# A change to a kernel

A Trainium2 kernel in Tile. Each change is traced through the code before it is run; then its result is given, and at the end why.

## The inputs

From the reference program:

~~~python
kernel_name = 'mk_cond_seq_d2_seqx_r2_d6ee20'
~~~

The reference program's inputs, by name, type and shape:

~~~text
x: float32 [4, 1024, 512]
cond_1024: float32 [4, 512]
mask_BxSxSx11_ik0: int32 [4, 1024, 1024, 11]
L0_cond_W_self: float32 [512, 1024]
L0_cond_b_self: float32 [512]
L0_cond_w_bias: float32 [11]
L0_cond_b_bias: float32 []
L0_cond_Wq: float32 [2, 512, 512]
L0_cond_bq: float32 [2, 512]
L0_cond_Wk: float32 [2, 512, 512]
L0_cond_bk: float32 [2, 512]
L0_cond_Wout: float32 [2, 16, 32, 512]
L0_cond_bout: float32 [2, 512]
L1_cond_W_mod: float32 [512, 3072]
L1_cond_b_mod: float32 [3072]
L1_cond_W_qkv: float32 [512, 3072]
L1_cond_W_out: float32 [1024, 512]
L1_cond_b_out: float32 [512]
L1_cond_W1: float32 [512, 2048]
L1_cond_b1: float32 [2048]
L1_cond_W2: float32 [2048, 512]
L1_cond_b2: float32 [512]
~~~

## The kernel

This version passes the check below. Parts that the changes do not touch are left out, as marked.

~~~python
from contextlib import ExitStack
import numpy as np
import concourse.bacc as bacc
import concourse.bass as bass
import concourse.tile as tile
from concourse import mybir
from concourse._compat import with_exitstack
from concourse.bass_utils import run_bass_kernel_spmd
from concourse.masks import make_identity
F32 = mybir.dt.float32
I32 = mybir.dt.int32
AF = mybir.ActivationFunctionType
ALU = mybir.AluOpType
AX = mybir.AxisListType
PSUM = bass.MemoryType.PSUM
P = 128
S = 1024
F = 512
FC = F // P
NT = S // P
GH, GD, NG, NL = 16, 32, 20, 11
GHC = P // GD
GCH = GH // GHC
NEG = 9000000000000000.0
H, D = 16, 64
INNER = H * D
MLP = 2048
MC = MLP // P
NGRP = 4
EPS = 1e-05
# ... lines 31 to 57 left out
):
    nc = tc.nc
    B = cond.shape[0]
    NTA = B * NT
    KV = B * NG
    def row(ap):
        return ap.unsqueeze(0)
    def evac(k, o, i):
        if k % 2 == 0:
            nc.scalar.copy(o, i)
        else:
            nc.vector.tensor_copy(o, i)
    cst = ctx.enter_context(tc.tile_pool(name="cst", bufs=1))
    ident = cst.tile([P, P], F32, name="ident")
    make_identity(nc, ident)
    eps = cst.tile([P, 1], F32, name="eps")
    nc.vector.memset(eps, EPS)
    def one_hot(k, b):
        return ident[32 * k : 32 * k + B, 32 * k + b : 32 * k + b + 1].to_broadcast([B, P])
    N_VEC = FC + 2 * FC + 2 * FC + MC + 6 * FC
    V_SELF, V_K, V_Q, V_1, V_MOD = 0, FC, 3 * FC, 5 * FC, 5 * FC + MC
    vecs = cst.tile([P, N_VEC], F32, name="vecs")
    modT = cst.tile([P, 4 * FC, B], F32, name="modT")
    SH_A, SC_A, SH_M, SC_M = 0, FC, 2 * FC, 3 * FC
    gates = cst.tile([P, F], F32, name="gates")
    mv1 = cst.tile([P, NTA, 2], F32, name="mv1")
    mv2 = cst.tile([P, NTA, 2], F32, name="mv2")
    rs1 = cst.tile([P, NTA], F32, name="rs1")
    rs2 = cst.tile([P, NTA], F32, name="rs2")
    def statistics(xt, mv, pool):
        st = pool.tile([P, 6], F32, name="st", tag="st", bufs=2)
        nc.vector.bn_stats(st, xt)
        nc.vector.bn_aggr(mv, st)
    def rstd(rs, mv, a, b):
        nc.scalar.activation(rs[:, a:b], mv[:, a:b, 1], AF.Sqrt, bias=eps)
        nc.vector.reciprocal(rs[:, a:b], rs[:, a:b])
    def spread(k, b, pg):
        nc.tensor.matmul(pg, lhsT=one_hot(k, b), rhs=gates[32 * k : 32 * k + B, :], start=True, stop=True)
        return pg
    x1d = [tc.dram_tile([P, F], F32, name=f"x1d{i}") for i in range(NTA)]
    x2d = [tc.dram_tile([P, F], F32, name=f"x2d{i}") for i in range(NTA)]
    with ExitStack() as gctx:
        KC0 = GH * 2 * NG // P
        HF = GH * NG
        gp = gctx.enter_context(tc.tile_pool(name="gp", bufs=1))
        kp = gp.tile([P, B, FC, 2 * HF], F32, name="kp")
        qbB = gp.tile([P, B, 2 * HF], F32, name="qbB")
        vb = gp.tile([P, B, KC0, P], F32, name="vb")
        qrB = gp.tile([P, B, F], F32, name="qrB")
        bsB = gp.tile([P, F], F32, name="bsB")
        wx = gp.tile([P, FC, F], F32, name="wx")
        scT = gp.tile([P, FC, 32], F32, name="scT")
        wb = gp.tile([P, NL], F32, name="wb")
        bb = gp.tile([P, 1], F32, name="bb")
        bmB = gp.tile([P, F], F32, name="bmB")
        boB = gp.tile([P, F], F32, name="boB")
        with ExitStack() as sctx:
            sp = sctx.enter_context(tc.tile_pool(name="sp", bufs=1))
            sps = sctx.enter_context(tc.tile_pool(name="sps", bufs=4, space=PSUM))
            mps = sctx.enter_context(tc.tile_pool(name="mps", bufs=2, space=PSUM))
            vcq = sp.tile([KV, 2 * F], F32, name="vcq")
            cnd = sp.tile([B, F], F32, name="cnd")
# ... lines 120 to 124 left out
            wq_in = sp.tile([P, FC, F], F32, name="wq_in")
            for t, src in ((wx, w_selfT[:F]), (wq_in, w_selfT[F:])):
                nc.sync.dma_start(t, src.rearrange("(c p) f -> p c f", p=P))
            rows = sp.tile([N_VEC, P], F32, name="rows")
# ... lines 129 to 137 left out
            for d in range(2):
                for src in (gwkT, gwq, gwoT):
                    t = sp.tile([P, FC, F], F32, name=f"w{d}", tag=f"w{len(ws)}")
                    nc.sync.dma_start(t, src[d].rearrange("(c p) f -> p c f", p=P))
                    ws.append(t)
            gboB = sp.tile([KV, 2, F], F32, name="gboB")
# ... lines 144 to 148 left out
            pv = sps.tile([P, F], F32, name="pv", tag="s")
            nc.tensor.transpose(pv[:, :N_VEC], rows, ident[:N_VEC, :N_VEC])
            nc.vector.tensor_copy(vecs, pv[:, :N_VEC])
            silu = sp.tile([B, F], F32, name="silu")
            nc.scalar.activation(silu, cnd, AF.Silu)
            condT = sp.tile([P, FC, B], F32, name="condT")
            nc.vector.memset(scT, 0.0)
            for t, src in ((condT, cnd), (scT[:, :, :B], silu)):
                pc = sps.tile([P, FC, B], F32, name="pc", tag="s")
# ... lines 158 to 160 left out
            pq = sps.tile([P, F], F32, name="pq", tag="s")
# ... lines 162 to 165 left out
            qrows = sp.tile([B, F], F32, name="qrows")
            nc.vector.tensor_copy(qrows, pq[:B])
            for b in range(B):
                pr = sps.tile([P, F], F32, name="pr", tag="s")
                nc.tensor.matmul(pr, lhsT=one_hot(0, b), rhs=qrows, start=True, stop=True)
                evac(b, qrB[:, b, :], pr)
            nz = sp.tile([KV, 1], F32, name="nz")
# ... lines 173 to 175 left out
            vcqT = sp.tile([P, 2 * FC, KV], F32, name="vcqT")
            for h in range(2):
                pt = sps.tile([P, FC, P], F32, name="pt", tag="s")
# ... lines 179 to 182 left out
            sfT = sp.tile([P, FC, KV], F32, name="sfT")
            for c in range(FC):
                pf = sps.tile([P, F], F32, name="pf", tag="s")
# ... lines 186 to 197 left out
            spr = sp.tile([KV, B, 2, GH, 2, NG], F32, name="spr")
# ... lines 199 to 205 left out
            own = sp.tile([P, KC0, GHC, GD], F32, name="own")
# ... lines 207 to 220 left out
            for d in range(2):
                wk, wq, wo = ws[3 * d : 3 * d + 3]
                pk = sps.tile([P, GCH, KV], F32, name="pk", tag="s")
# ... lines 224 to 232 left out
                po = sps.tile([P, F], F32, name="pvr", tag="s")
# ... lines 234 to 237 left out
                v = sp.tile([KV, F], F32, name="vrow", tag="vrow", bufs=2)
                nc.vector.tensor_tensor(v, po[:KV], gboB[:, d, :], ALU.add)
                vrow.append(v)
                kh = sp.tile([P, GCH, KV], F32, name="kh", tag="kh", bufs=2)
# ... lines 242 to 247 left out
                kbd = sp.tile([P, GCH, B, GHC, NG], F32, name="kbd", tag="kbd", bufs=2)
# ... lines 249 to 254 left out
                def placed(t, c):
                    return t.rearrange("p b (h d m) -> p b h d m", d=2, m=NG)[:, :, c * GHC : (c + 1) * GHC, d, :]
                for c in range(GCH):
                    flat = kbd[:, c].rearrange("p b h m -> p (b h m)")
                    for f in range(FC):
                        pw = sps.tile([P, B, GHC, NG], F32, name="pw", tag="s")
# ... lines 261 to 268 left out
                    pb = sps.tile([P, B, GHC, NG], F32, name="pb", tag="s")
# ... lines 270 to 277 left out
            for b in range(B):
                pv2 = mps.tile([P, KC0, P], F32, name="pv2", tag="m")
# ... lines 280 to 289 left out
        rp = ctx.enter_context(tc.tile_pool(name="rp", bufs=1, side="right", reuse_waits="tile"))
        qp = ctx.enter_context(tc.tile_pool(name="qp", bufs=1, side="right", reuse_waits="tile"))
        VB = 4
        xl, hT, wqk, wv, qT, kT, w1g, part = {}, {}, {}, {}, {}, {}, {}, {}
        NORM = ((x1d, mv1, rs1, SH_A, SC_A), (x2d, mv2, rs2, SH_M, SC_M))
        def norm_load(st, k):
            for i in range(k * VB, (k + 1) * VB):
                t = rp.tile([P, F], F32, name="xl", tag="xl", bufs=VB)
                nc.sync.dma_start(t, NORM[st][0][i])
                xl[st, i] = t
        def norm_row(st, i):
            _, mv, rs, _, _ = NORM[st]
            nc.vector.tensor_scalar(
                xl[st, i], xl[st, i], mv[:, i, 0:1], rs[:, i : i + 1], ALU.subtract, ALU.mult
            )
        def norm_rows(st, k):
            for i in range(k * VB, (k + 1) * VB):
                norm_row(st, i)
        def norm_T(st, k, c, bank, on_act=True):
# ... lines 309 to 312 left out
            elif c == 0:
                hT[st, k] = rp.tile([P, FC, VB * P], F32, name="hT", tag="hT", bufs=2)
# ... lines 315 to 324 left out
        def load_w(held, key, tag, src, cols):
            t = rp.tile([P, FC, 2, P], F32, name=tag, tag=tag, bufs=1 if tag == "wv" else 2)
            for k, col in enumerate(cols):
                nc.sync.dma_start(t[:, :, k, :], src[:, col : col + P].rearrange("(c p) f -> p c f", p=P))
            held[key] = t
        def load_qk(b, gp):
            load_w(wqk, (b, gp), "wqk", w_qkv, (gp * P, INNER + gp * P))
        def load_v(b, g):
            col = 2 * INNER + g * 2 * P
            load_w(wv, (b, g), "wv", w_qkv, (col, col + P))
        def load_w1(i, tag):
            load_w(w1g, i, tag, w1, (i * P, MLP // 2 + i * P))
        def mm_qk(b, gp, k, n, half, bank):
            held = (qT, kT)[k]
            if (b, gp) not in held:
                held[b, gp] = qp.tile([P, S], F32, name="qk"[k] + "T", tag="qk"[k] + "T", bufs=2)
# ... lines 341 to 357 left out
        HB = F // 2
        def sums_a(e, o, a11, a12, a21, a22):
            e.tensor_tensor(o[0], a21, a22, ALU.add)
            e.tensor_tensor(o[1], o[0], a11, ALU.subtract)
            e.tensor_tensor(a21, a11, a21, ALU.subtract)
            e.tensor_tensor(o[2], a12, o[1], ALU.subtract)
        def sums_b(e, o, b11, b12, b21, b22):
            e.tensor_tensor(o[0], b12, b11, ALU.subtract)
            e.tensor_tensor(o[1], b22, o[0], ALU.subtract)
            e.tensor_tensor(b12, b22, b12, ALU.subtract)
            e.tensor_tensor(o[2], b21, o[1], ALU.subtract)
        def seven(get, short, lhs, rhs, nk, room, done, nq=2, view=lambda t: t):
# ... lines 370 to 372 left out
            def product(t, which, fresh=False):
                for q in range(nq):
                    for k in range(nk):
                        nc.tensor.matmul(
                            t[:, q * width : (q + 1) * width],
                            lhsT=lhs(which, q, k),
                            rhs=rhs(which, q, k),
                            start=(fresh and q == 0 and k == 0),
                            stop=(k == nk - 1),
                            skip_group_check=True,
                        )
            def keep_c():
                s5.append(short())
                nc.scalar.copy(s5[0], c)
            def start_d():
                nc.vector.tensor_tensor(d, b, s5[0], ALU.add)
            def last():
                s6 = room()
                nc.vector.tensor_tensor(s6, view(b), view(s5[0]), ALU.add)
                done(1, 1, s6)
            return {
                "a": (lambda: product(a, 0, True), lambda: nc.scalar.copy(b, a)),
                "c": (lambda: product(c, 4, True), keep_c),
                "b": (lambda: product(b, 5), start_d),
                "a2": (lambda: product(a, 1), lambda: done(0, 0, a)),
                "b2": (lambda: product(b, 6), last),
                "d": (lambda: product(d, 2), lambda: done(0, 1, d)),
                "b3": (lambda: product(b, 3), lambda: done(1, 0, b)),
            }
        def with_four(**kw):
            parts = seven(**kw)
            def step(n):
                for f in parts[n]:
                    f()
            return [lambda n=n: step(n) for n in ("a", "c", "b", "a2", "b2", "d", "b3")]
        later = []
        def with_two(**kw):
            parts = seven(**kw)
            def step(names, order):
                for n in names:
                    parts[n][0]()
                later.extend(parts[n][1] for n in order)
            return [
                lambda names=names, order=order: step(names, order)
                for names, order in (("ca", "ca"), (("b", "a2"), ("a2", "b")), (("b2", "d"), ("b2", "d")), (("b3",), ("b3",)))
            ]
        ex, tx = {}, {}
        PIECE = {0: (0, 0), 1: (0, 1), 3: (1, 1), 6: (1, 0)}
        SUM_A, SUM_B = {4: 0, 5: 1, 2: 2}, {4: 0, 5: 1, 3: 2}
        def weight_sums(e, key, w, home):
            ex[key] = home()
            o = [ex[key][:, k * HB : (k + 1) * HB].rearrange("p (c f) -> p c f", c=2) for k in range(3)]
            sums_a(e, o, w[:, :2, 0, :], w[:, 2:, 0, :], w[:, :2, 1, :], w[:, 2:, 1, :])
        def of_weights(key, w, which, c):
            if which in SUM_A:
                at = SUM_A[which] * HB + c * P
                return ex[key][:, at : at + P]
            h, f = PIECE[which]
            return w[:, 2 * f + c, h, :]
        def row_sums(b):
            tx[b] = xp.tile([P, 6, F], F32, name="tx", tag="tx")
# ... lines 434 to 436 left out
            def one():
                nc.vector.tensor_tensor(o[0], b12, b11, ALU.subtract)
                nc.vector.tensor_tensor(o[1], b22, o[0], ALU.subtract)
            def two(k, e=nc.gpsimd):
                if k == 0:
                    e.tensor_tensor(b12, b22, b12, ALU.subtract)
                else:
                    e.tensor_tensor(o[2], b21, o[1], ALU.subtract)
            return one, two
        def of_rows(b, which, c):
            if which in SUM_B:
                return tx[b][:, 2 * SUM_B[which] + c, :]
            f, r = {0: (0, 0), 1: (1, 0), 2: (1, 1), 6: (0, 1)}[which]
            return hT[0, 2 * b + r][:, 2 * f + c, :]
        hs, hx = {}, {}
        def mlp_rows():
            h = hT[1, 0]
            if "mlp" not in tx:
                tx["mlp"] = xp.tile([P, 6, F], F32, name="tx", tag="tx")
            o = [tx["mlp"][:, k, :].rearrange("p (c r) -> p c r", c=2) for k in range(3)]
            sums_b(nc.gpsimd, o, h[:, :2, :HB], h[:, :2, HB:], h[:, 2:, :HB], h[:, 2:, HB:])
        def mlp_weights(e, i, home):
            weight_sums(e, i, w1g[i], home)
        def up_lhs(p):
            return lambda which, q, c: of_weights(2 * p + q, w1g[2 * p + q], which, c)
        def up_rhs(which, q, c):
            if which in SUM_B:
                return tx["mlp"][:, SUM_B[which], c * HB : (c + 1) * HB]
            f, r = {0: (0, 0), 1: (1, 0), 2: (1, 1), 6: (0, 1)}[which]
            return hT[1, 0][:, 2 * f + c, r * HB : (r + 1) * HB]
        def hidden(p, i, j):
            k = 2 * (2 * j + i)
            return hs[p][:, k : k + 2, :].rearrange("p q r -> p (q r)")
        def gelu(p, i, j, t):
            o = hidden(p, i, j)
            for q in (1, 0):
                m = i * MC // 2 + 2 * p + q
                cols = slice(q * HB, (q + 1) * HB)
                nc.scalar.activation(o[:, cols], t[:, cols], AF.Gelu, bias=vecs[:, V_1 + m : V_1 + m + 1])
        def up_sums(p):
            h = [hs[p][:, 2 * k : 2 * k + 2, :] for k in range(4)]
            sums_a(nc.vector, [hx[p][:, k] for k in range(3)], *h)
        ctx.enter_context(tc.manual_schedule())
        wp = gctx.enter_context(tc.tile_pool(name="wp", bufs=2, reuse_waits="tile"))
        ps = gctx.enter_context(tc.tile_pool(name="ps", bufs=1, space=PSUM))
        xs, adjs, xT, nzs, pfs, pas, sf, sfT2, msk, wts, att_t, softs = ({} for _ in range(12))
        def g_load(i):
            xs[i] = wp.tile([P, F], F32, name="xs", tag="xs", bufs=7)
            nc.sync.dma_start(xs[i], x[i * P : (i + 1) * P, :])
            adjs[i] = wp.tile([P, 2, NG * NL], I32, name="a", tag="a", bufs=2)
            for d in range(2):
                nc.sync.dma_start(adjs[i][:, d, :], adj[d, i * P : (i + 1) * P, :])
        def g_sum(i):
            nzs[i] = wp.tile([P, 1], F32, name="nz", tag="nz", bufs=4)
            junk = wp.tile([P, F], F32, name="junk", tag="junk", bufs=1)
            nc.scalar.activation(junk, xs[i], AF.Copy, accum_out=nzs[i])
        def opened(t):
            nc.tensor.matmul(t, lhsT=ident, rhs=wx[:, 0, : t.shape[-1]], start=True, stop=True)
        def g_start(i):
            pfs[i] = ps.tile([P, F], F32, name="pf", tag="pf", bufs=2)
            if i < 2:
                opened(pfs[i])
            nz = nzs.pop(i)
            nc.vector.tensor_scalar(nz, nz, 0.0, None, ALU.not_equal)
            nc.vector.scalar_tensor_tensor(pfs[i], qrB[:, i // NT, :], nz, bsB, ALU.mult, ALU.add)
        def g_startscores(i):
            pas[i] = ps.tile([P, 2, F], F32, name="pa", tag="pa")
            if i == 0:
                for n in range(2):
                    opened(pas[i][:, n, :])
            nc.scalar.copy(pas[i][:, :, :HF], qbB[:, i // NT, :].rearrange("p (n k) -> p n k", n=2))
        def g_xT(i):
            pt = ps.tile([P, FC, P], F32, name="pt", tag="tr")
            for c in range(FC):
                nc.tensor.transpose(pt[:, c, :], xs[i][:, c * P : (c + 1) * P], ident)
            xT[i] = wp.tile([P, FC, P], F32, name="xT", tag="xT")
            nc.scalar.copy(xT[i], pt)
        def g_self(i):
            for c in range(FC):
                nc.tensor.matmul(
                    pfs[i], lhsT=xT[i][:, c, :], rhs=wx[:, c, :], start=False, stop=(c == FC - 1),
                    skip_group_check=True,
                )
            del xT[i]
        def g_selfout(i):
            sf[i] = wp.tile([P, F], F32, name="sf", tag="sf", bufs=4)
            nc.scalar.copy(sf[i], pfs.pop(i))
        def g_selfT(i):
            pt = ps.tile([P, FC, P], F32, name="pt2", tag="tr")
            for c in range(FC):
                nc.tensor.transpose(pt[:, c, :], sf[i][:, c * P : (c + 1) * P], ident)
            sfT2[i] = wp.tile([P, FC, P], F32, name="sfT2", tag="sfT2", bufs=1)
            nc.scalar.copy(sfT2[i], pt)
        def g_mask1(i):
            af = wp.tile([P, 2 * NG, NL], F32, name="af", tag="af", bufs=1)
            nc.gpsimd.tensor_copy(af.rearrange("p m l -> p (m l)"), adjs.pop(i).rearrange("p d k -> p (d k)"))
            ab = wp.tile([P, 2 * NG, NL], F32, name="ab", tag="ab", bufs=1)
            nc.gpsimd.tensor_tensor(ab, af, wb.unsqueeze(1).to_broadcast([P, 2 * NG, NL]), ALU.mult)
            msk[i] = af, ab
        def g_mask2(i):
            af, ab = msk[i]
            on, add, mul = (wp.tile([P, 2 * NG], F32, name=n, tag=n) for n in ("on", "add", "mul"))
            nc.vector.tensor_reduce(on, af, axis=AX.X, op=ALU.add)
            nc.vector.tensor_reduce(add, ab, axis=AX.X, op=ALU.add)
            nc.vector.tensor_scalar(mul, on, 0.0, float(1.0 / np.sqrt(GD)), ALU.is_gt, ALU.mult)
            nc.vector.tensor_scalar(on, on, 0.0, -NEG, ALU.is_le, ALU.mult)
            nc.vector.scalar_tensor_tensor(add, add, bb, on, ALU.add, ALU.add)
            msk[i] = mul, add
# ... lines 545 to 557 left out
        def g_soft1(i):
            t = wp.tile([P, GH, 2 * NG], F32, name="t", tag="t", bufs=1)
            half = [P, 2, GH // 2, 2 * NG]
            nc.vector.tensor_tensor(
                t.rearrange("p (n h) k -> p n h k", n=2),
                pas.pop(i)[:, :, :HF].rearrange("p n (h k) -> p n h k", k=2 * NG),
                msk[i][0].unsqueeze(1).unsqueeze(1).to_broadcast(half),
                ALU.mult,
            )
            softs[i] = t
        def g_soft2(i):
            t = softs[i]
            nc.gpsimd.tensor_tensor(t, t, msk.pop(i)[1].unsqueeze(1).to_broadcast([P, GH, 2 * NG]), ALU.add)
        flat = [P, 2 * GH, NG]
        def g_soft3(i):
            mx = wp.tile([P, 2 * GH], F32, name="mx", tag="mx")
            tm = softs[i].rearrange("p h (d m) -> p (h d) m", d=2)
            nc.vector.tensor_reduce(mx, tm, axis=AX.X, op=ALU.max)
            nc.vector.tensor_tensor(tm, tm, mx.unsqueeze(2).to_broadcast(flat), ALU.subtract)
        def g_soft4(i):
            nc.scalar.activation(softs[i], softs[i], AF.Exp)
        def g_soft5(i):
            sm = wp.tile([P, 2 * GH], F32, name="sm2", tag="sm2")
            tm = softs.pop(i).rearrange("p h (d m) -> p (h d) m", d=2)
            nc.vector.tensor_reduce(sm, tm, axis=AX.X, op=ALU.add)
            nc.vector.reciprocal(sm, sm)
            wts[i] = wp.tile([P, 2 * GH, NG], F32, name="wts", tag="wts", bufs=1)
            nc.gpsimd.tensor_tensor(wts[i], tm, sm.unsqueeze(2).to_broadcast(flat), ALU.mult)
        def g_weightsT(i):
            att_t[i] = wp.tile([P, KC0, P], F32, name="wT", tag="wT", bufs=1)
            w = wts.pop(i).rearrange("p h m -> p (h m)")
            pt = ps.tile([P, KC0, P], F32, name="pt3", tag="wt")
            for k in range(KC0):
                nc.tensor.transpose(pt[:, k, :], w[:, k * P : (k + 1) * P], ident)
            nc.scalar.copy(att_t[i], pt)
        pos = {}
        def g_startattend(i):
            pos[i] = ps.tile([P, F], F32, name="po", tag="po")
            if i == 0:
                opened(pos[i])
            nc.scalar.copy(pos[i], sf.pop(i))
        def g_attend(i):
            for k in range(KC0):
                at = k * 3 * GD
                nc.tensor.matmul(
                    pos[i][:, at : at + P],
                    lhsT=att_t[i][:, k, :],
                    rhs=vb[:, i // NT, k, :],
                    start=False,
                    stop=(k == KC0 - 1),
                    skip_group_check=True,
                )
            del att_t[i]
        def g_rows(i):
            nc.vector.scalar_tensor_tensor(xs[i], pos.pop(i), 0.0, xs[i], ALU.max, ALU.add)
            nc.sync.dma_start(x1d[i], xs[i])
        mods = {}
        CW = F // 2
        def g_modload(r):
            kind, half = divmod(r, 2)
            if r == 2:
                for k, (at, bias) in enumerate(((2 * F, b_out), (5 * F, b2))):
                    nc.sync.dma_start(bmB[64 * k : 64 * (k + 1)], row(b_mod[at : at + F]).broadcast_to([64, F]))
                    nc.sync.dma_start(boB[64 * k + 32 : 64 * k + 64], row(bias).broadcast_to([32, F]))
            mods[r] = wp.tile([P, FC, 4, CW], F32, name="wm", tag="wm", bufs=1)
            for k, blk in enumerate(((0, 1, 3, 4), (2, 5))[kind]):
                at = blk * F + half * CW
                nc.sync.dma_start(mods[r][:, :, k, :], w_mod[:, at : at + CW].rearrange("(c p) f -> p c f", p=P))
        def g_mod(r):
            kind, half = divmod(r, 2)
            pm = ps.tile([P, F], F32, name="pm", tag="tr")
# ... lines 629 to 644 left out
            mrow = wp.tile([P, F], F32, name="mrow", tag="junk", bufs=1)
            nc.scalar.copy(mrow[:, :CW], pm[:, :CW])
            pt = ps.tile([P, 2, 4, 32], F32, name="ptm", tag="tr")
# ... lines 648 to 657 left out
        def do(f, i):
            if 0 <= i < NTA:
                f(i)
        def bank_l0(name):
            return ps.tile([P, F], F32, name=name, tag="tr")
        def bank_pf(name):
            return ps.tile([P, F], F32, name=name, tag="pf", bufs=2)
        todo = [(0, 0, k, n, half, bank_pf) for k in range(2) for n in range(2) for half in range(2)]
        def ahead(n):
            for _ in range(n):
                mm_qk(*todo.pop(0))
# ... lines 669 to 716 left out
    xp = ctx.enter_context(tc.tile_pool(name="xp", bufs=1, side="right", reuse_waits="tile"))
    vp = ctx.enter_context(tc.tile_pool(name="vp", bufs=1, side="right", reuse_waits="tile"))
    octx = ctx.enter_context(ExitStack())
    op_ = octx.enter_context(tc.tile_pool(name="op", bufs=1, side="right", reuse_waits="tile"))
    pctx = ctx.enter_context(ExitStack())
    ps = pctx.enter_context(tc.tile_pool(name="ps2", bufs=1, space=PSUM))
    with ExitStack() as actx:
        ap_ = actx.enter_context(tc.tile_pool(name="ap", bufs=1, reuse_waits="tile"))
        MM = dict(tag="mm", bufs=2)
        q1, q2 = (ps.tile([P, F], F32, name=n, tag=n) for n in ("q1", "q2"))
        two_banks = {"ma": q2, "mb": q1, "mc": q1, "md": q2}
        NP = 2 * NGRP
        GW = 2 * P
        U = 32
        KC = S // P
        QB = 256
        QT = QB // P
        NB = S // QB
        wout, gate = {}, {}
        vt, oT, xr, wn, wd, wT = {}, {}, {}, {}, {}, {}
        def bank(name):
            return ps.tile([P, F], F32, name=name, **MM)
        def load_out(b, g):
            t = op_.tile([P, 2, F], F32, name="wout", tag="wout", bufs=2)
            nc.sync.dma_start(t, w_out[g * GW : (g + 1) * GW, :].rearrange("(c p) f -> p c f", p=P))
            wout[b, g] = t
        def gate_out(b, g):
            t = wout[b, g]
            for p in range(2):
                nc.gpsimd.tensor_tensor(t[:, p, :], t[:, p, :], gate[b][0], ALU.mult)
        def load_rows(b, n):
            t = op_.tile([P, F], F32, name="xr", tag="xr", bufs=NT)
            nc.sync.dma_start(t, x1d[b * NT + n])
            xr[b, n] = t
        def gate_rows(b, n):
            nc.gpsimd.tensor_tensor(xr[b, n], xr[b, n], gate[b][1], ALU.add)
        def gates_of(b):
            got = []
            for k in range(2):
                t = op_.tile([P, F], F32, name=f"gate{k}", tag=f"gate{k}")
                nc.scalar.copy(t, spread(k, b, bank("pg")))
                got.append(t)
            gate[b] = got
        def short():
            return op_.tile([P, F], F32, name="s", tag="s", bufs=2)
        def home_ex():
            return xp.tile([P, 3 * HB], F32, name="ex", tag="ex", bufs=2)
        def qk_sums(b, gp):
            weight_sums(nc.gpsimd, ("qk", b, gp), wqk[b, gp], home_ex)
        def v_sums(b, g):
            weight_sums(nc.gpsimd, ("v", b, g), wv[b, g], home_ex)
        def keys_of(t):
            return t.rearrange("p (m k c) -> p m k c", c=4, k=32)
        def keys_at(b, gp, j):
            return kT[b, gp].rearrange("p (c m k) -> p m k c", c=4, m=NT)[:, 4 * j : 4 * j + 4]
        def qk_steps(b, gp):
            def room():
                return keys_at(b, gp, 1)
            def done(i, j, t):
                for k, held in enumerate((qT, kT)):
                    if (b, gp) not in held:
                        held[b, gp] = qp.tile([P, S], F32, name="qk"[k] + "T", tag="qk"[k] + "T", bufs=2)
                if i == 0:
                    nc.scalar.mul(qT[b, gp][:, j * F : (j + 1) * F], t, float(D**-0.5))
                elif j == 0:
                    nc.scalar.copy(keys_at(b, gp, 0), keys_of(t))
# ... lines 783 to 787 left out
        def v_steps(b, g):
            def at(i, j):
                if (b, g) not in vt:
                    vt[b, g] = vp.tile([P, NT, GW], F32, name="v", tag="v", bufs=2)
                return vt[b, g][:, VB * j : VB * (j + 1), i * P : (i + 1) * P]
            def rows_of(t):
                return t.rearrange("p (n f) -> p n f", n=VB)
            def done(i, j, t):
                if (i, j) != (1, 1):
                    nc.scalar.copy(at(i, j), rows_of(t))
# ... lines 798 to 802 left out
        def attend(b, gp, k):
            po = ps.tile([P, QB], F32, name="pav", **MM)
# ... lines 805 to 815 left out
            if k == 0:
                oT[b, gp] = op_.tile([P, S], F32, name="oT", tag="oT", bufs=3)
# ... lines 818 to 821 left out
        def project(b, g, n):
            po = ps.tile([P, F], F32, name="pout", **MM)
# ... lines 824 to 837 left out
        def scores(b, gp, t):
            sc = [ps.tile([P, S], F32, name="psc", tag="sc", bufs=2) for _ in range(2)]
# ... lines 840 to 850 left out
        def largest(sc):
            mx = ap_.tile([P, 1], F32, name="mx", tag="mx", bufs=4)
            nc.vector.tensor_reduce(mx, sc, axis=AX.X, op=ALU.max, negate=True)
            return mx
        def weights(sc, mx):
            w = ap_.tile([P, S], F32, name="w", tag="w", bufs=4)
            sm = ap_.tile([P, 1], F32, name="sm", tag="sm", bufs=4)
            nc.scalar.activation(w, sc, AF.Exp, bias=mx, accum_out=sm)
            return w, sm
        def scaled(j, w, sm):
            nc.vector.reciprocal(sm, sm)
            if j == 0:
                nc.scalar.mul(w, w, sm)
            else:
                nc.gpsimd.tensor_scalar(w, w, sm, None, ALU.mult)
        def turn(b, gp, t, j):
            k, at = divmod(t, QT)
            if at == 0:
                wd[j] = ap_.tile([P, 4 * KC, QT, U], F32, name="wd", tag=f"wd{j}", bufs=1 + j)
                if j == 0:
                    wT[b, gp, k] = ap_.tile([P, 2, 4, KC, QT * U], F32, name="wT", tag="wT", bufs=2)
            nc.vector.transpose(wd[j][:, :, at, :], wn.pop((b, gp, t, j)).rearrange("p (m k) -> p m k", k=U))
            if at == QT - 1:
                flat = wd[j].rearrange("p m t q -> p (m t q)")
                for u in range(4):
                    nc.sync.dma_start(
                        wT[b, gp, k][:, j, u].rearrange("p m q -> p (m q)"), flat[U * u : U * (u + 1), :]
                    )
        def home_q(tag):
            return lambda: qp.tile([P, S], F32, name="ex", tag=tag, bufs=2)
        def home_v():
            return vp.tile([P, NT, GW], F32, name="hs", tag="v", bufs=2)
        def halves():
            two = [ps.tile([P, S], F32, name="up", tag="sc", bufs=2) for _ in range(2)]
            return {n: two[k // 2][:, k % 2 * F : (k % 2 + 1) * F] for k, n in enumerate(("ma", "mb", "mc", "md"))}
        fill = []
        NS = B * NP * NT
        LAG = 4
        chain = []
        def add(lo, hi, units, place, f, *args):
            fill.append((lo, hi, units, place, lambda: f(*args)))
        def add_steps(lo, hi, units, steps):
            for k, f in enumerate(steps):
                chain.append(len(fill))
                add(lo + k, hi + k, units * (1 if k == 3 else 2), 2, f)
        ORDER = (
            ("qk", 0, -5, -5, -11, -8), ("v", 0, -1, 0, -12, -6), ("qk", 1, 2, 3, -5, -2),
            ("qk", 2, 8, 11, 2, 5), ("v", 1, 9, 16, 4, 6), ("qk", 3, 16, 19, 10, 13),
            ("qk", 4, 24, 27, 18, 21), ("v", 2, 25, 31, 20, 22), ("qk", 5, 32, 35, 26, 29),
            ("qk", 6, 40, 43, 34, 37), ("v", 3, 40, 47, 35, 38), ("qk", 7, 48, 48, 42, 45),
        )
        for b in range(B):
            s0 = b * NP * NT
            for kind, n, lo, hi, ld, sm in ORDER:
                if b == 0 and lo < 8:
                    if (kind, n) == ("qk", 0):
                        continue
                    lo, hi, sm = (0, 0, -1) if kind == "v" else (4, 4, 1)
                units, load, sums, steps = (
                    (1, load_qk, qk_sums, qk_steps) if kind == "qk" else (1.05, load_v, v_sums, v_steps)
                )
                if b > 0 or lo >= 8:
                    add(s0 + ld, s0 + ld, 0, 0, load, b, n)
                add(s0 + sm, s0 + sm, 0, 4, sums, b, n)
                add_steps(s0 + lo, s0 + hi, units, steps(b, n))
            for gp in range(NP):
                g, p = divmod(gp, 2)
                at = s0 + gp * NT
                if gp == 0 and b > 0:
                    for h, (ld, rws, tr) in enumerate(
                        ((-16, (-15, -14, -14, -13), -12), (-10, (-9, -9, -8, -8), -7))
                    ):
                        add(at + ld, at + ld, 0, 0, norm_load, 0, 2 * b + h)
                        for n, rw in enumerate(rws):
                            add(at + rw, at + rw, 0, 4, norm_row, 0, (2 * b + h) * VB + n)
# ... lines 926 to 931 left out
                for k in range(NB):
                    lo = at + QT * k + LAG
                    add(lo, lo + (lo < NS - 8), 2, 1, attend, b, gp, k)
                if p == 1:
                    for n in range(NT):
                        lo = at + QT * (NB - 1) + LAG + (3 if g == 0 else 2)
                        add(lo, lo + 7, 1, 2, project, b, g, n)
                if gp == 0:
                    lo = max(at - 3, 0)
                    add(lo, lo, 0.5, 2, gates_of, b)
                    for n in range(NT):
                        lo = at + (1 + n if b == 0 else 13 + n // 2)
                        add(lo, lo, 0, 0, load_rows, b, n)
                        add(lo + 1, lo + 1, 0, 4, gate_rows, b, n)
                if p == 0:
                    add(at + 8, at + 8, 0, 0, load_out, b, g)
                    add(at + 9, at + 9, 0, 4, gate_out, b, g)
        add(3, 3, 0, 4, rstd, rs1, mv1, NT, NTA)
        add(NS - 20, NS - 20, 0, 4, rstd, rs2, mv2, 0, 3 * NT)
        add(NS - 16, NS - 16, 0, 0, norm_load, 1, 0)
        for n in range(VB):
            add(NS - 15 + n, NS - 15 + n, 0, 4, norm_row, 1, n)
        for c in range(FC):
            add(NS - 11 + c // 2, NS - 11 + c // 2, 0.4, 3, norm_T, 1, 0, c, bank)
        def put_w1(i, t):
            w1g[i] = t
            for k in range(2):
                col = k * MLP // 2 + i * P
                nc.sync.dma_start(t[:, :, k, :], w1[:, col : col + P].rearrange("(c p) f -> p c f", p=P))
        def put_w1_rows():
            t = rp.tile([P, FC, VB * P], F32, name="w1h", tag="hT", bufs=2)
            for k in range(2):
                put_w1(3 + k, t[:, :, k * HB : (k + 1) * HB].rearrange("p c (k f) -> p c k f", k=2))
        for i in range(3):
            add(NS - 12 + i, NS - 12 + i, 0, 0, load_w1, i, "wqk" if i < 2 else "wv")
        add(NS - 7, NS - 7, 0, 0, put_w1_rows)
        add(NS - 8, NS - 8, 0, 4, mlp_rows)
        for i in range(4):
            at = NS - (10, 9, 6, 5)[i]
            add(at, at, 0, 4, mlp_weights, nc.gpsimd, i, home_ex if i < 2 else home_q("qk"[i - 2] + "T"))
        def room0():
            hs[0] = hs.get(0) or home_v()
            return hidden(0, 1, 1)
        def done0(i, j, t):
            hs[0] = hs.get(0) or home_v()
            if (i, j) != (1, 1):
                nc.scalar.copy(hidden(0, i, j), t)
# ... lines 979 to 982 left out
        where = [f[0] for f in fill]
        inside = set(chain)
        def load_of(ks):
            used = {}
            for k in ks:
                used[where[k]] = used.get(where[k], 0) + fill[k][2]
            return used
        def order_chain():
            used = load_of(k for k in range(len(fill)) if k not in inside)
            best = {0: (0, ())}
            for s in range(-8, NS):
                new = {}
                for n, (cost, at) in best.items():
                    load = used.get(s, 0)
                    for m in range(2):
                        if m > 0:
                            if n + m > len(chain) or not fill[chain[n + m - 1]][0] <= s <= fill[chain[n + m - 1]][1]:
                                break
                            load += fill[chain[n + m - 1]][2]
                        if n + m < len(chain) and fill[chain[n + m]][1] <= s:
                            continue
                        c = cost + load * load
                        if n + m not in new or c < new[n + m][0]:
                            new[n + m] = c, (at, (s,) * m)
                best = new
            at = best[len(chain)][1]
            slots = []
            while at:
                at, part_ = at
                slots.append(part_)
            for k, s in zip(chain, [s for part_ in reversed(slots) for s in part_]):
                where[k] = s
        def order_others():
            used = load_of(range(len(fill)))
            moved = True
            while moved:
                moved = False
                for k, (lo, hi, units, _, _) in enumerate(fill):
                    if k in inside:
                        continue
                    to = min(range(lo, hi + 1), key=lambda s: used.get(s, 0) - (units if s == where[k] else 0))
                    if used.get(to, 0) + units < used[where[k]] - 1e-9:
                        used[where[k]] -= units
                        used[to] = used.get(to, 0) + units
                        where[k] = to
                        moved = True
        for _ in range(4):
            order_chain()
            order_others()
        kinds = {}
        for k, f in enumerate(fill):
            if k not in inside:
                kinds.setdefault((f[0], f[1], f[2], f[3]), []).append(k)
        for ks in kinds.values():
            for k, w in zip(ks, sorted(where[k] for k in ks)):
                where[k] = w
        def emit(a, b):
            for s in range(a, b):
                for _, k in sorted((f[3], k) for k, f in enumerate(fill) if where[k] == s):
                    fill[k][4]()
        first_sums, more_sums = row_sums(0)
# ... lines 1044 to 1047 left out
        before = None
        for s in range(NS + 1):
# ... lines 1050 to 1064 left out
            if s < NS:
# ... lines 1066 to 1068 left out
                before = now
            if s < NS:
                emit(s, s + 1)
        sc_banks = halves()
        late = []
        second = with_four(
            get=sc_banks.get, short=short, lhs=up_lhs(1), rhs=up_rhs, nk=2, room=short,
            done=lambda i, j, t: late.append((i, j, t)),
        )
        for k in (0, 3):
            second[k]()
        for i in (5, 6):
            t = home_q("qk"[i - 5] + "T")()
            put_w1(i, t.rearrange("p (c k f) -> p c k f", c=FC, k=2))
        for i in range(2):
            for j in range(2):
                gelu(0, i, j, hidden(0, i, j))
        emit(NS, NS + 2)
        for k in (1, 2, 4, 5, 6):
            second[k]()
        emit(NS + 2, NS + 4)
        hs[1] = home_v()
        for i, j, t in late:
            gelu(1, i, j, t)
    with ExitStack() as mctx:
        mp = mctx.enter_context(tc.tile_pool(name="mp", bufs=1, reuse_waits="tile"))
        hs[2] = mp.tile([P, NT, HB], F32, name="hs2")
        hs[3] = mp.tile([P, NT, HB], F32, name="hs3")
        put_w1(7, mp.tile([P, FC, 2, P], F32, name="w1_7"))
        for i in range(4, MC // 2):
            mlp_weights(nc.vector, i, lambda: mp.tile([P, 3 * HB], F32, name="ex", tag="ex", bufs=4))
        emit(NS + 4, NS + 24)
        octx.close()
        pctx.close()
        mp2 = mctx.enter_context(tc.tile_pool(name="mp2", bufs=1, reuse_waits="tile"))
        ps = mctx.enter_context(tc.tile_pool(name="ps3", bufs=1, space=PSUM))
        w2s = [mp2.tile([P, 4, F], F32, name=f"w2_{k}") for k in range(4)]
        for k in (0, 2, 1, 3):
            nc.sync.dma_start(w2s[k], w2[k * F : (k + 1) * F, :].rearrange("(c p) f -> p c f", p=P))
        w2x = [mp2.tile([P, 3, 4, HB], F32, name=f"w2x{k}") for k in range(2)]
        for p in range(4):
            hx[p] = mp2.tile([P, 3, 2, HB], F32, name=f"hx{p}")
        up_banks, dn_banks = (
            {n: ps.tile([P, F], F32, name=n + x) for n in ("ma", "mb", "mc", "md")} for x in "ud"
# ... lines 1113 to 1116 left out
        gate2, bias2 = (tx["mlp"][:, k, :] for k in (3, 4))
        def dn_lhs(which, t, c):
            p, q = divmod(c, 2)
            rows = slice(t * P, (t + 1) * P)
            at = {4: 0, 5: 1, 2: 2}.get(which)
            if at is not None:
                return hx[p][:, at, q, rows]
            return hs[p][:, 2 * {0: 0, 1: 1, 6: 2, 3: 3}[which] + q, rows]
        def dn_rhs(which, t, c):
            k, r = divmod(c, 4)
            at = {4: 0, 5: 1, 3: 2}.get(which)
            if at is not None:
                return w2x[k][:, at, r, :]
            h, f = {0: (0, 0), 1: (1, 0), 2: (1, 1), 6: (0, 1)}[which]
            return w2s[2 * h + k][:, r, f * HB : (f + 1) * HB]
        def new_bank(name):
            flip.append(0)
            return up_banks[("ma", "mc")[len(flip) % 2]]
        def short():
            return mp2.tile([P, F], F32, name="s", tag="s", bufs=3)
        flip = []
        rows2 = {}
        NB2 = NTA // VB
        for k in range(NB2):
            b = k * VB // NT
            nxt = k + 1
            if nxt < NB2:
# ... lines 1144 to 1161 left out
            def between():
# ... lines 1163 to 1170 left out
                for n in range(VB):
                    i = k * VB + n
                    rows2[n] = rp.tile([P, F], F32, name="x2", tag="xl", bufs=VB)
# ... lines 1174 to 1176 left out
                for n in range(VB):
                    nc.gpsimd.tensor_tensor(rows2[n], rows2[n], bias2, ALU.add)
            def dn_done(i, j, t):
                y = t if (i, j) == (1, 1) else short()
                g = gate2[:, j * HB : (j + 1) * HB].unsqueeze(1).to_broadcast([P, 2, HB])
                nc.vector.tensor_tensor(
                    y.rearrange("p (t f) -> p t f", t=2), t.rearrange("p (t f) -> p t f", t=2), g, ALU.mult
                )
                for n in range(2):
                    o = rows2[2 * i + n][:, j * HB : (j + 1) * HB]
                    nc.vector.tensor_tensor(o, o, y[:, n * HB : (n + 1) * HB], ALU.add)
                    if (i, j) in ((0, 1), (1, 0)):
                        at = k * VB + 2 * i + n
                        nc.sync.dma_start(out[at * P : (at + 1) * P, :], rows2[2 * i + n])
            steps = with_four(
                get=dn_banks.get, short=short, lhs=dn_lhs, rhs=dn_rhs, nk=MC // 2, room=short, done=dn_done
# ... lines 1193 to 1203 left out
):
# ... lines 1205 to 1234 left out
    for name, a in ins.items():
        a = np.ascontiguousarray(a)
        arrays[f"in_{name}"] = a
        args.append(nc.dram_tensor(f"in_{name}", a.shape, mybir.dt.from_np(a.dtype), kind="ExternalInput").ap())
    args.append(nc.dram_tensor("out_0", (nb * s, f), F32, kind="ExternalOutput").ap())
# ... lines 1240 to 1244 left out
~~~

## The check

Each version is built for the chip and then run in the instruction-level simulator with its race detector on. The run must end, and the outputs must be finite and agree with the reference within bounds. A version can fail by a data race, a semaphore race, a deadlock, NaN or inf, wrong values, a read of memory that it has not written, or a refusal by the build. The simulator fills memory that was never written with NaN and refuses most reads of bytes that still belong to an earlier tile. Tile gives a tile its slot at its first write; tiles of one tag take their slots in the order in which the code first writes them, while other ready work may be reordered; a deadlock over slots is found when the kernel is built.

## Change 1, to the kernel above

~~~diff
--- before.py
+++ after.py
@@ -737,7 +737,7 @@
         def bank(name):
             return ps.tile([P, F], F32, name=name, **MM)
         def load_out(b, g):
-            t = op_.tile([P, 2, F], F32, name="wout", tag="wout", bufs=2)
+            t = op_.tile([P, 2, F], F32, name="wout", tag="wout", bufs=1)
             nc.sync.dma_start(t, w_out[g * GW : (g + 1) * GW, :].rearrange("(c p) f -> p c f", p=P))
             wout[b, g] = t
         def gate_out(b, g):
@@ -758,9 +758,9 @@
                 got.append(t)
             gate[b] = got
         def short():
-            return op_.tile([P, F], F32, name="s", tag="s", bufs=2)
+            return op_.tile([P, F], F32, name="s", tag="s", bufs=1)
         def home_ex():
-            return xp.tile([P, 3 * HB], F32, name="ex", tag="ex", bufs=2)
+            return xp.tile([P, 3 * HB], F32, name="ex", tag="ex", bufs=1)
         def qk_sums(b, gp):
             weight_sums(nc.gpsimd, ("qk", b, gp), wqk[b, gp], home_ex)
         def v_sums(b, g):
@@ -866,7 +866,7 @@
         def turn(b, gp, t, j):
             k, at = divmod(t, QT)
             if at == 0:
-                wd[j] = ap_.tile([P, 4 * KC, QT, U], F32, name="wd", tag=f"wd{j}", bufs=1 + j)
+                wd[j] = ap_.tile([P, 4 * KC, QT, U], F32, name="wd", tag=f"wd{j}", bufs=2)
                 if j == 0:
                     wT[b, gp, k] = ap_.tile([P, 2, 4, KC, QT * U], F32, name="wT", tag="wT", bufs=2)
             nc.vector.transpose(wd[j][:, :, at, :], wn.pop((b, gp, t, j)).rearrange("p (m k) -> p m k", k=U))
@@ -894,25 +894,32 @@
                 chain.append(len(fill))
                 add(lo + k, hi + k, units * (1 if k == 3 else 2), 2, f)
         ORDER = (
-            ("qk", 0, -5, -5, -11, -8), ("v", 0, -1, 0, -12, -6), ("qk", 1, 2, 3, -5, -2),
-            ("qk", 2, 8, 11, 2, 5), ("v", 1, 9, 16, 4, 6), ("qk", 3, 16, 19, 10, 13),
-            ("qk", 4, 24, 27, 18, 21), ("v", 2, 25, 31, 20, 22), ("qk", 5, 32, 35, 26, 29),
-            ("qk", 6, 40, 43, 34, 37), ("v", 3, 40, 47, 35, 38), ("qk", 7, 48, 48, 42, 45),
+            ("qk", 0, -5, -5), ("v", 0, -1, 0), ("qk", 1, 2, 3), ("qk", 2, 8, 11), ("v", 1, 9, 16), ("qk", 3, 16, 19),
+            ("qk", 4, 24, 27), ("v", 2, 25, 31), ("qk", 5, 32, 35), ("qk", 6, 40, 43), ("v", 3, 40, 47), ("qk", 7, 48, 48),
         )
+        ends = {"qk": [None, None], "v": [None]}
+        behind = []
         for b in range(B):
             s0 = b * NP * NT
-            for kind, n, lo, hi, ld, sm in ORDER:
+            for kind, n, lo, hi in ORDER:
                 if b == 0 and lo < 8:
                     if (kind, n) == ("qk", 0):
+                        ends[kind] = ends[kind][1:]
                         continue
-                    lo, hi, sm = (0, 0, -1) if kind == "v" else (4, 4, 1)
+                    lo, hi = (0, 0) if kind == "v" else (4, 4)
                 units, load, sums, steps = (
                     (1, load_qk, qk_sums, qk_steps) if kind == "qk" else (1.05, load_v, v_sums, v_steps)
                 )
                 if b > 0 or lo >= 8:
-                    add(s0 + ld, s0 + ld, 0, 0, load, b, n)
-                add(s0 + sm, s0 + sm, 0, 4, sums, b, n)
+                    old = ends[kind].pop(0)
+                    if old is not None:
+                        behind.append((len(fill), old, 1))
+                    add(-1, -1, 0, 0, load, b, n)
+                if chain:
+                    behind.append((len(fill), chain[-2], 0))
+                add(-1, -1, 0, 4, sums, b, n)
                 add_steps(s0 + lo, s0 + hi, units, steps(b, n))
+                ends[kind].append(chain[-1])
             for gp in range(NP):
                 g, p = divmod(gp, 2)
                 at = s0 + gp * NT
@@ -944,8 +951,8 @@
                         add(lo, lo, 0, 0, load_rows, b, n)
                         add(lo + 1, lo + 1, 0, 4, gate_rows, b, n)
                 if p == 0:
-                    add(at + 8, at + 8, 0, 0, load_out, b, g)
-                    add(at + 9, at + 9, 0, 4, gate_out, b, g)
+                    add(at + 16, at + 16, 0, 0, load_out, b, g)
+                    add(at + 17, at + 17, 0, 4, gate_out, b, g)
         add(3, 3, 0, 4, rstd, rs1, mv1, NT, NTA)
         add(NS - 20, NS - 20, 0, 4, rstd, rs2, mv2, 0, 3 * NT)
         add(NS - 16, NS - 16, 0, 0, norm_load, 1, 0)
@@ -966,9 +973,9 @@
             add(NS - 12 + i, NS - 12 + i, 0, 0, load_w1, i, "wqk" if i < 2 else "wv")
         add(NS - 7, NS - 7, 0, 0, put_w1_rows)
         add(NS - 8, NS - 8, 0, 4, mlp_rows)
-        for i in range(4):
-            at = NS - (10, 9, 6, 5)[i]
-            add(at, at, 0, 4, mlp_weights, nc.gpsimd, i, home_ex if i < 2 else home_q("qk"[i - 2] + "T"))
+        for i in range(3):
+            at = NS - (10, 9, 6)[i]
+            add(at, at, 0, 4, mlp_weights, nc.gpsimd, i, home_q("qk"[i - 1] + "T") if i > 0 else home_ex)
         def room0():
             hs[0] = hs.get(0) or home_v()
             return hidden(0, 1, 1)
@@ -1029,9 +1036,11 @@
         for _ in range(4):
             order_chain()
             order_others()
+        for k, n, late in behind:
+            where[k] = where[n] + late
         kinds = {}
         for k, f in enumerate(fill):
-            if k not in inside:
+            if k not in inside and k not in {k for k, _, _ in behind}:
                 kinds.setdefault((f[0], f[1], f[2], f[3]), []).append(k)
         for ks in kinds.values():
             for k, w in zip(ks, sorted(where[k] for k in ks)):
@@ -1072,14 +1081,14 @@
         sc_banks = halves()
         late = []
         second = with_four(
-            get=sc_banks.get, short=short, lhs=up_lhs(1), rhs=up_rhs, nk=2, room=short,
+            get=sc_banks.get, short=short, lhs=up_lhs(1), rhs=up_rhs, nk=2,
+            room=lambda: rp.tile([P, F], F32, name="s6", tag="xl", bufs=VB),
             done=lambda i, j, t: late.append((i, j, t)),
         )
         for k in (0, 3):
             second[k]()
-        for i in (5, 6):
-            t = home_q("qk"[i - 5] + "T")()
-            put_w1(i, t.rearrange("p (c k f) -> p c k f", c=FC, k=2))
+        put_w1(5, home_q("qT")().rearrange("p (c k f) -> p c k f", c=FC, k=2))
+        mlp_weights(nc.vector, 3, home_q("kT"))
         for i in range(2):
             for j in range(2):
                 gelu(0, i, j, hidden(0, i, j))
@@ -1094,7 +1103,8 @@
         mp = mctx.enter_context(tc.tile_pool(name="mp", bufs=1, reuse_waits="tile"))
         hs[2] = mp.tile([P, NT, HB], F32, name="hs2")
         hs[3] = mp.tile([P, NT, HB], F32, name="hs3")
-        put_w1(7, mp.tile([P, FC, 2, P], F32, name="w1_7"))
+        for i in (6, 7):
+            put_w1(i, mp.tile([P, FC, 2, P], F32, name=f"w1_{i}"))
         for i in range(4, MC // 2):
             mlp_weights(nc.vector, i, lambda: mp.tile([P, 3 * HB], F32, name="ex", tag="ex", bufs=4))
         emit(NS + 4, NS + 24)
~~~

### Trace

1. The hunks, in order.
- `load_out`: tag "wout" goes from 2 to 1 slots.
- `short`: tag "s" from 2 to 1. `home_ex`: tag "ex" from 2 to 1.
- `turn`: tag "wd0" from 1 to 2; "wd1" stays at 2.
- `ORDER` loses its load and sum times. `ends` and `behind` tie each load or sum to chain steps; "wqk", "wv" and "ex" are touched.
- `load_out`/`gate_out` move from `at + 8`/`at + 9` to `at + 16`/`at + 17`.
- `mlp_weights` runs for 0 to 2 in the fill. Item 1 goes to tag "qT", item 2 to "kT".
- `where[k] = where[n] + late`, with those entries kept out of `kinds`.
- `second` gets `room` from tag "xl". `w1` block 5 goes to "qT", sums 3 to "kT".
- Block 6 gets its own tile in `mp`.

2. Space. "wout" frees 2*512*4 = 4096 B, "s" 2048 B, and "ex" 3*256*4 = 3072 B. "wd0" adds 4*8*2*32*4 = 8192 B. The net is 1024 B less per partition in that phase. In `mp`, `w1_6` adds 4*2*128*4 = 4096 B; `ap_` is closed by then, and its "w" tag alone gave 4*4096 B. No suspicion of size follows from the printed lines.

3. "ex" with one slot. Is a sum tile overwritten while a chain still reads it? New sums sit at `where[chain[-2]]`, place 4, after the step there at place 2. The step left over is `b3`, `product(b, 3)`. `of_weights` sends `which` 3 to `PIECE`, because `SUM_A` holds 4, 5 and 2 only. The last reader of `ex` (product 2, in step "b2","d") is thus emitted before the next sums. `SUM_A` closes this.

4. Load times. `ends["qk"]` starts as [None, None]. qk 0 drops one, qk 1 appends its end, and qk 2 pops None and loads at -1. Later qk loads come one slot after the end of the chain two back, which matches two "wqk" slots. For v, `ends["v"]` holds one end, matching one slot. Could sums come before their load? v 2 loads after v 1 ends, while its sums wait for the third step of qk 4, with qk 3 between. The load comes first. At the tail, qk 7 ends by its base + 51 = `NS - 13`, and `load_w1` starts at `NS - 12`.

5. "s" with one slot. `keep_c` takes it and `last` reads it, within one chain. Chains are emitted one after another, and `later` keeps its order. `second` gets another tag for `s6`, so `s5` and `s6` do not compete there. Lines of `v_steps` and `seven` are left out; nothing is concluded from them.

6. "wout" with one slot. For group g of batch b, with s0 = 64b, `at` = s0 + 16g. The load is at s0+16g+16 and the gate at s0+16g+17. `project` starts at (s0+16g+8) + 2*3 + 4 + (3 or 2), i.e. s0+16g+21 for g = 0 and +20 otherwise, running to at most +28. The next load is at s0+16g+32, so the single slot is free. For the last group the load falls on NS and the gate on NS+1, inside `emit(NS, NS + 2)`; `project` starts at NS+4. The wout slot itself holds up.

7. What else does the moved `gate_out` read? `nc.gpsimd.tensor_tensor(t[:, p, :], t[:, p, :], gate[b][0], ALU.mult)`. `gate[b][0]` is written in `gates_of`: `t = op_.tile([P, F], F32, name=f"gate{k}", tag=f"gate{k}")`, in a pool with `bufs=1`. Tag "gate0" has one slot, and each batch takes a new tile of it.
`gates_of(b)` is at `max(at - 3, 0)` with gp = 0: slot 0 for batch 0, slot 61 for batch 1.
Batch 0's readers are `gate_out(0, g)`: previously 9, 25, 41, 57, all below 61. Now they are 17, 33, 49 and 65. The last is above 61.

8. Could that order be changed by the fill planner? `gates_of` has lo = hi = 61 and `gate_out(0, 3)` has lo = hi = 65. `order_others` picks from `range(lo, hi + 1)`, one value each. `kinds` only permutes entries with equal lo and hi. Neither is in `behind`. Is there a second batch? `rstd(rs2, mv2, 0, 3 * NT)` reads up to 3*NT columns of a tile with B*NT, so B is at least 3. Both 61 and 65 are below NS, and the loop emits both.

9. Does the old Python handle save the read? `gate[b] = got` replaces only key 1, so `gate[0][0]` still names batch 0's tile. The read at slot 65 is an accessor of that tile, and its release depends on all accessors. At slot 61, `nc.scalar.copy(t, spread(k, b, bank("pg")))` is the first write of batch 1's tile and needs the only "gate0" slot. It therefore has to wait for the GpSimd multiply emitted at slot 65.

10. Can GpSimd reach that multiply while ScalarE stands at the copy? The block is under `tc.manual_schedule()`, so emission order stands. The Trainium skill on PSUM states that ScalarE and GpSimdE queues are strict FIFO. Behind the copy on ScalarE stand the `nc.scalar.activation(w, sc, AF.Exp, ...)` of later slots. In front of the multiply on GpSimd stand the `scaled` calls with j = 1 for slots between, `nc.gpsimd.tensor_scalar(w, w, sm, None, ALU.mult)`, which need those `w`. The copy waits for the multiply, the multiply stands behind `scaled`, `scaled` waits for Exp, and Exp stands behind the copy: a cycle. In this cycle the slot has to be granted at the copy while the multiply, emitted later, still holds it.
The same happens at each following boundary: gate at 64b+65 against `gates_of` at 64b+61. "gate1" is unaffected, since its `gate_rows` readers end early in each batch.

11. Remaining places. Sums 1 go to "qT" at NS-9, after the slots of pair 6 end; the scores lines are partly left out. Block 5 and sums 3 take fourth tiles late, after the last pair. `mlp_weights(nc.vector, 3, ...)` reads `w1g[3]`, put at NS-7. The `s6` tile in "xl" follows the norm rows, read by `norm_T` from NS-11. Block 6 is loaded before the `range(4, 8)` sums. The operands of the sums are SBUF fp32 on VectorE and GpSimd, which is legal.

12. Weighing. The one fault found is the single "gate0" slot, asked for at 61 while its holder is still to be read at 65. It follows from fixed numbers and does not depend on timing. As slots go only to first writes after release, stale data is not the expected form; the slot wait cannot be met, and the build should report the cycle. The forecast is a deadlock.

Verdict before the run: it deadlocks (chance of passing: 4 in 100).

### Result

The version was refused by the build.

~~~text
ValueError: Not enough space for pool "mp2" with 86 kb per partition, max_allocated=0 in MemoryType.SB. There was 85.0625 kb per partition left
  Pool allocated at kernel.py:1113
  line 1251, in kernel: cond_block_kernel(tc, *args)
~~~

## Trying a fix

The message says "mp2" needs 86 kb and 85.0625 remain. Its tiles need 32 for `w2s`, 24 for `w2x`, 24 for `hx` and 6 for "s". The change gives back 3 kb in `xp` but adds the 4 kb `w1_6` in `mp`; that tile tips it. Sums 1, 2 and 3 each leave a fourth `HB` piece unused in their [P, S] tiles. Sums 4 fit those pieces, so one 3 kb `mp` tile goes without a new slot in attention. Hidden behind the message are step 10's "gate0" cycle and a slip in `ends`: the initial `None` is not dropped for v 0, so v 1 pops it and loads at -1 although v 0's steps read the only "wv" slot until 3. Batch gates can move to `at + 2`; "v" must start empty.

~~~diff
--- before.py
+++ after.py
@@ -420,12 +420,18 @@
         PIECE = {0: (0, 0), 1: (0, 1), 3: (1, 1), 6: (1, 0)}
         SUM_A, SUM_B = {4: 0, 5: 1, 2: 2}, {4: 0, 5: 1, 3: 2}
+        def sums_at(key, k):
+            return (ex[k + 1], 3 * HB) if key == 4 else (ex[key], k * HB)
         def weight_sums(e, key, w, home):
-            ex[key] = home()
-            o = [ex[key][:, k * HB : (k + 1) * HB].rearrange("p (c f) -> p c f", c=2) for k in range(3)]
+            if home is not None:
+                ex[key] = home()
+            o = [
+                t[:, at : at + HB].rearrange("p (c f) -> p c f", c=2)
+                for t, at in (sums_at(key, k) for k in range(3))
+            ]
             sums_a(e, o, w[:, :2, 0, :], w[:, 2:, 0, :], w[:, :2, 1, :], w[:, 2:, 1, :])
         def of_weights(key, w, which, c):
             if which in SUM_A:
-                at = SUM_A[which] * HB + c * P
-                return ex[key][:, at : at + P]
+                t, at = sums_at(key, SUM_A[which])
+                return t[:, at + c * P : at + (c + 1) * P]
             h, f = PIECE[which]
             return w[:, 2 * f + c, h, :]
@@ -898,5 +904,5 @@
             ("qk", 4, 24, 27), ("v", 2, 25, 31), ("qk", 5, 32, 35), ("qk", 6, 40, 43), ("v", 3, 40, 47), ("qk", 7, 48, 48),
         )
-        ends = {"qk": [None, None], "v": [None]}
+        ends = {"qk": [None, None], "v": []}
         behind = []
         for b in range(B):
@@ -945,5 +951,5 @@
                         add(lo, lo + 7, 1, 2, project, b, g, n)
                 if gp == 0:
-                    lo = max(at - 3, 0)
+                    lo = at + 2 if b > 0 else 0
                     add(lo, lo, 0.5, 2, gates_of, b)
                     for n in range(NT):
@@ -1106,6 +1112,7 @@
         for i in (6, 7):
             put_w1(i, mp.tile([P, FC, 2, P], F32, name=f"w1_{i}"))
-        for i in range(4, MC // 2):
-            mlp_weights(nc.vector, i, lambda: mp.tile([P, 3 * HB], F32, name="ex", tag="ex", bufs=4))
+        mlp_weights(nc.vector, 4, None)
+        for i in range(5, MC // 2):
+            mlp_weights(nc.vector, i, lambda: mp.tile([P, 3 * HB], F32, name="ex", tag="ex", bufs=3))
         emit(NS + 4, NS + 24)
         octx.close()
~~~

The space left becomes 88.0625 kb against 86. Sums 1 to 3 exist before sums 4 are written, and their tiles stay live for the later products. Batch 1's gates come at 66, after the old reader at 65 and before `gate_rows` at 78. The load of v 1 follows v 0's last step. The risk lies in left-out readers of `ex`, in the order around the shortened tags, and in slot waits not yet seen. A pass is more likely than not. Chance of passing: 66 in 100.

The patched version passed the check.

The pass confirms that the patched version builds and agrees with the reference; it was not run on a chip. It cures the space fault and keeps the single slots, the second "wd0" tile and block 6 in `mp`. The `gates_of` and `ends` hunks were never run alone, so neither is proven needed. From batch 1 on, the gates come five slots later, and sums 4 depend on three other tiles. Reducing the `bufs=3` of "s" in `mp2` is another place, but it rests on left-out lines.

## Why change 1 failed

The rule comes from the message: a pool must fit in the space per partition that the pools open beside it leave. Before the change, block 6 lay in a "kT" tile that was already open and "ex" had two slots in `xp`, which left 86.0625 KiB for the same request. The savings in "wout" and the attention's "s", and the growth of "wd0", were in pools already closed, so they could not count there.

In a fixed emission order, a load into a tag with one slot has to follow the last reader of the tile in it where that reader depends on work behind the load. The earlier `ORDER` kept this by fixed times: `load_v` for v 1 stood at 4, after v 0's steps. The queue in `ends` keeps it only if its first entry stands for the tile that really holds the slot. The run did not reach that fault.

On a chip. The build refuses this version, so no program exists and nothing reaches a chip.

The trace in hindsight. Step 2 went wrong. It set "`w1_6` adds 4*2*128*4 = 4096 B" against the closed `ap_`, and never added up `mp2`, which opens into that same space.

Step 4 is false too where it says that `ends["v"]` holds one end, "matching one slot". The entry is `None`, and v 0 appends its end behind it. v 2 then pops the end of v 0, so "v 2 loads after v 1 ends" is false as well. The patched version starts with `"v": []`. That fault was not reached in the run.

Steps 7 to 10 name a deadlock on "gate0" (61 against 65). The patched version moves batch 1's `gates_of` to 66, and no run showed that deadlock. The build stopped on space without reporting a slot wait, so the forecast in step 12 missed the fault that was reported.

Step 11 puts sums 1 at `NS - 9`, "after the slots of pair 6 end". Pair 6 has the slots `NS - 16` to `NS - 9`, so `NS - 9` is its last slot. Whether its reads of "qT" are all emitted before the sums rests on loop lines that are left out.

To carry over. When a change moves a tile into a pool that stays open, sum the pools alive at each later pool opening, and count only savings in pools still open there. When a slot count drops to one, or a queue of ends replaces fixed times, follow the queue from its initial entries.
